# A change to a kernel

A Trainium2 kernel in raw Bass for eight cores. Each change is traced through the code before it is run; then its result is given, and at the end why.

## The inputs

From the reference program:

~~~python
kernel_name = 'mk_sandwich_d1_jaxref_1024_4a10fc'
def setup_inputs(seed: int = 0):
    np.random.seed(seed)
    _w = jnp.asarray
    def _L0_attn_setup():
        import jax, jax.numpy as jnp
        import numpy as np
        B, S, HID = (4, 1024, 1024)
        H, D = (16, 64)
        NEG_INF = -10000000000.0
        def rope_alternate(inputs, position, min_timescale=1.0, max_timescale=10000.0):
            d = inputs.shape[-1]
            half = d // 2
            fraction = 2.0 * jnp.arange(half, dtype=jnp.float32) / d
            timescale = min_timescale * (max_timescale / min_timescale) ** fraction
            sinusoid = position[:, :, None, None] / timescale
            sin, cos = (jnp.sin(sinusoid), jnp.cos(sinusoid))
            first, second = jnp.split(inputs, 2, axis=-1)
            return jnp.concatenate([(first * cos - second * sin).astype(inputs.dtype), (second * cos + first * sin).astype(inputs.dtype)], axis=-1)
        key = jax.random.key(seed)
        k1, k2, k3 = jax.random.split(key, 3)
        x = jax.random.normal(k1, (B, S, HID), dtype=jnp.float32)
        wqkv = jax.random.normal(k2, (HID, 3 * H * D), dtype=jnp.float32) * (1.0 / np.sqrt(HID))
        wo = jax.random.normal(k3, (H * D, HID), dtype=jnp.float32) * (1.0 / np.sqrt(H * D))
        return {'x': x, 'wqkv': wqkv, 'wo': wo}
    _L0_attn_in = _L0_attn_setup()
    def _L0_ffn_setup():
        import jax, jax.numpy as jnp
        import numpy as np
        HIDDEN = 1024
        INNER = 4096
        def _weight_quant(w):
            scale = 1.0 / jnp.clip(jnp.mean(jnp.abs(w)), 1e-05)
            wq = jnp.clip(jnp.round(w * scale), -1.0, 1.0) / scale
            return w + jax.lax.stop_gradient(wq - w)
        def _act_quant(x):
            scale = 127.0 / jnp.clip(jnp.max(jnp.abs(x), axis=-1, keepdims=True), 1e-05)
            xq = jnp.clip(jnp.round(x * scale), -128.0, 127.0) / scale
            return x + jax.lax.stop_gradient(xq - x)
        def _bitlinear(x, w):
            return jnp.einsum('bsi,oi->bso', _act_quant(x), _weight_quant(w))
        key = jax.random.key(seed)
        k0, k1, k2, k3 = jax.random.split(key, 4)
        x = jax.random.normal(k0, (4, 2048, HIDDEN), dtype=jnp.float32)
        w_gate = jax.random.normal(k1, (INNER, HIDDEN), dtype=jnp.float32) / np.sqrt(HIDDEN)
        w_up = jax.random.normal(k2, (INNER, HIDDEN), dtype=jnp.float32) / np.sqrt(HIDDEN)
        w_down = jax.random.normal(k3, (HIDDEN, INNER), dtype=jnp.float32) / np.sqrt(INNER)
        return {'x': x, 'w_gate': w_gate, 'w_up': w_up, 'w_down': w_down}
    _L0_ffn_in = _L0_ffn_setup()
    _d = {
        "L0_attn_x": _L0_attn_in["x"],
        "L0_attn_wqkv": _L0_attn_in["wqkv"],
        "L0_attn_wo": _L0_attn_in["wo"],
        "L0_ffn_w_gate": _L0_ffn_in["w_gate"],
        "L0_ffn_w_up": _L0_ffn_in["w_up"],
        "L0_ffn_w_down": _L0_ffn_in["w_down"],
    }
    _x0 = _d["L0_attn_x"]
    _d["L0_attn_x"] = jax.random.normal(jax.random.fold_in(jax.random.key(seed), 1), (4, 4096, 1024), dtype=_x0.dtype)
    del _x0
    return _d
~~~

## The kernel

This version passes the check below. Parts that the changes do not touch are left out, as marked.

~~~python
import numpy as np
import ml_dtypes
from contextlib import ExitStack
import concourse.bass as bass
import concourse.mybir as mybir
from concourse.bass_utils import run_bass_kernel_spmd
F32 = mybir.dt.float32
BF16 = mybir.dt.bfloat16
FP8 = mybir.dt.float8e4
AF = mybir.ActivationFunctionType
ALU = mybir.AluOpType
AX = mybir.AxisListType.X
B, S, DM, H, DH, INNER = 4, 4096, 1024, 16, 64, 4096
NT = 2048
NKB = S // 128
EPS = 1e-5
MAGIC = 12582912.0
PI = 3.14159274
C1 = 6.28125
C2 = 0.0019353071795864769
MASKED = -8e10
NCH = 8
NWT = 48
NWA = 24
NWB = 4 * (NWT - NWA)
FIRST = [(kind, j) for kind in "KVQ" for j in range(4)]
LATER = [(kind, j) for j in range(4) for kind in "KV"] + [("Q", j) for j in range(4)]
def units(c):
    return LATER if c else FIRST
def slot_of(c, kind, j):
    return units(c).index((kind, j)) % 3 * 1024
def before_unit(c, i):
    cc, ii = (c, i - 3) if i >= 3 else (c - 1, i + 9)
    if cc < 0:
        return None, 0
    kind, j = units(cc)[ii]
    return kind, 4 * cc + j + 1
M_ORDER = []
for h_ in range(H):
    for s_ in range(4):
        chunks = [(h_, 4 * s_ + j, c) for j in range(4)
                  for c in range((4 * s_ + j) // 2 + 1)]
        late = [(h_, s_ - 1, None)] if s_ else [(h_ - 1, 3, None)] if h_ else []
        M_ORDER += chunks[:4] + late + chunks[4:]
M_ORDER += [(H - 1, 3, None)]
NM = len(M_ORDER) // H
NG = 40
NB = 2 * NG
def rows_at(h, s_):
    return M_ORDER.index((h, s_, None)) + 1
def blocks_at(h):
    return M_ORDER.index((h, 0, 0)) if h < H else len(M_ORDER)
def key_block(u):
    h, r = divmod(u, NB)
    s_ = 0 if r < 8 else 1 if r < 24 else 2 if r < 48 else 3
    return h, s_, r - 4 * s_ * (s_ + 1)
COST = [0.0]
for u_ in range(NB):
    s_, kb_ = key_block(u_)[1:]
    COST.append(COST[-1] + (2.0 if kb_ < 8 * s_ else 2.25 - (kb_ // 2 - 4 * s_) / 2))
def maxima_at(u):
    h, s_, kb = key_block(u)
    if h == 0 and s_ < 3:
        a, b, r0, k = rows_at(0, s_), rows_at(0, s_ + 1), 4 * s_ * (s_ + 1), 8 * s_ + 8
    elif h == 0:
        a, b, r0, k = rows_at(0, 3), blocks_at(2), 48, 32
    else:
        a, b, r0, k = blocks_at(h + 1), blocks_at(h + 2), 0, NB
    done = (COST[u % NB] - COST[r0]) / (COST[r0 + k] - COST[r0])
    return a + int((b - a) * done)
def build_nc():
    nc = bass.Bass("TRN2", target_bir_lowering=False)
    es = ExitStack()
    x_h = nc.dram_tensor("xp", [S, DM], F32, kind="ExternalInput")
    wk_h = nc.dram_tensor("wk", [DM, DM], F32, kind="ExternalInput")
    wq_h = nc.dram_tensor("wq", [DM, DM], F32, kind="ExternalInput")
    wv_h = nc.dram_tensor("wv", [DM, DM], F32, kind="ExternalInput")
    wo_h = nc.dram_tensor("wo", [DM, DM], F32, kind="ExternalInput")
    wg_h = nc.dram_tensor("wgt", [DM, INNER], F32, kind="ExternalInput")
    wu_h = nc.dram_tensor("wut", [DM, INNER], F32, kind="ExternalInput")
    wd_h = nc.dram_tensor("wdt", [INNER, DM], F32, kind="ExternalInput")
    mask_h = nc.dram_tensor("masks", [128, 512], BF16, kind="ExternalInput")
    pos_h = nc.dram_tensor("pos", [128, 1024], F32, kind="ExternalInput")
    frac_h = nc.dram_tensor("frac", [128, 1], F32, kind="ExternalInput")
    idn_h = nc.dram_tensor("ident", [128, 128], BF16, kind="ExternalInput")
    zero_h = nc.dram_tensor("zeros", [2, NT], BF16, kind="ExternalInput")
    out_h = nc.dram_tensor("out", [NT, DM], F32, kind="ExternalOutput")
    kt_h = nc.dram_tensor("kt", [8 * 128, S], BF16, kind="Internal")
    qt_h = nc.dram_tensor("qt", [8 * 128, NT], BF16, kind="Internal")
    val_h = nc.dram_tensor("v", [128, NKB * 1040], BF16, kind="Internal")
    ls_h = nc.dram_tensor("ls", [H, NT], F32, kind="Internal")
    rl_h = nc.dram_tensor("rl", [H, NT], F32, kind="Internal")
    ws_h = nc.dram_tensor("ws", [128, 3], F32, kind="Internal")
    ctx_h = nc.dram_tensor("ctx", [128, 8 * NT], BF16, kind="Internal")
    w_in = [wg_h, wu_h, wd_h]
    esP = ExitStack()
    pj = esP.enter_context(nc.psum_tensor("pj", [128, 3072], F32))
    tp = [esP.enter_context(nc.psum_tensor("tp%d" % i, [128, 1024], BF16))
          for i in range(2)]
    esP.close()
    esP = ExitStack()
    sp = esP.enter_context(nc.psum_tensor("sp", [128, 1536], F32))
    acc = esP.enter_context(nc.psum_tensor("acc", [128, 1024], F32))
    mp = [esP.enter_context(nc.psum_tensor("mp%d" % i, [128, 512], F32))
          for i in range(3)]
    esP.close()
    esP = ExitStack()
    esP.enter_context(nc.psum_tensor("sp_acc", [128, 2560], F32))
    mt = [esP.enter_context(nc.psum_tensor("mt%d" % i, [128, 1024], BF16))
          for i in range(3)]
    esP.close()
    lp = es.enter_context(nc.psum_tensor("lp", [128, 2048], F32))
    cp = es.enter_context(nc.psum_tensor("cp", [128, 1024], F32))
    dp = es.enter_context(nc.psum_tensor("dp", [128, 1024], F32))
    def sbuf(stack, name, shape, dt):
        return stack.enter_context(nc.sbuf_tensor(name, shape, dt))
    idn = sbuf(es, "idn", [128, 128], BF16)
    msk = sbuf(es, "msk", [128, 512], BF16)
    wsum = sbuf(es, "wsum", [128, NWA + NWB], F32)
    wpt = sbuf(es, "wpt", [128, 4], F32)
    wal = sbuf(es, "wal", [128, 3 * 128], F32)
    wtot = sbuf(es, "wtot", [128, 4], F32)
    wsc = sbuf(es, "wsc", [128, 4], F32)
    wm = sbuf(es, "wm", [128, 4], F32)
    wm127 = sbuf(es, "wm127", [128, 4], F32)
    cc = sbuf(es, "cc", [128, 2], F32)
    esW = ExitStack()
    wt = sbuf(esW, "wt", [128, 2 * 2048], F32)
    esW.close()
    woS = sbuf(es, "woS", [128, 8 * 1024], BF16)
    esA = ExitStack()
    wvS = sbuf(esA, "wvS", [128, 8 * 1024], BF16)
    xin = sbuf(esA, "xin", [128, 4 * 1024], F32)
    xn = sbuf(esA, "xn", [128, 4 * 1024], BF16)
    xnT = sbuf(esA, "xnT", [128, 2 * 4096], BF16)
    cosT = sbuf(esA, "cosT", [128, S], F32)
    sinT = sbuf(esA, "sinT", [128, S], F32)
    t1 = sbuf(esA, "t1", [128, 1024], F32)
    t2 = sbuf(esA, "t2", [128, 1024], F32)
    pos = sbuf(esA, "pos_s", [128, 1024], F32)
    ang = sbuf(esA, "ang", [128, 2 * 1024], F32)
    trn = sbuf(esA, "trn", [128, 1024], F32)
    tq = sbuf(esA, "tq", [128, 1024], F32)
    tab = sbuf(esA, "tab", [128, 2 * 1024], F32)
    wkS = sbuf(esA, "wkS", [128, 8 * 1024], BF16)
    wqS = sbuf(esA, "wqS", [128, 8 * 1024], BF16)
    kst = sbuf(esA, "kst", [128, 4 * 1024], BF16)
    vst = sbuf(esA, "vst", [128, 2 * 1040], BF16)
    wab = sbuf(esA, "wab", [128, 2048], F32)
    frac = sbuf(esA, "frac_s", [128, 1], F32)
    inv = sbuf(esA, "inv", [128, 1], F32)
    bsa = sbuf(esA, "bsa", [128, 2 * 12], F32)
    mva = sbuf(esA, "mva", [128, 2 * 2], F32)
    rsa = sbuf(esA, "rsa", [128, 2 * 2], F32)
    esA.close()
    wgS = sbuf(es, "wgS", [128, 8 * 4096], FP8)
    wuS = sbuf(es, "wuS", [128, 8 * 4096], FP8)
    wdS = sbuf(es, "wdS", [128, 32 * 1024], FP8)
    w8S = [wgS, wuS, wdS]
    esB = ExitStack()
    kT = [sbuf(esB, "kT%d" % i, [128, S], BF16) for i in range(3)]
    qT = [sbuf(esB, "qT%d" % i, [128, NT], BF16) for i in range(3)]
    vP = [sbuf(esB, "vP%d" % i, [128, NKB * 130 + 64], BF16) for i in range(2)]
    pt = sbuf(esB, "pt", [128, 3 * 1024], BF16)
    st = [sbuf(esB, "st%d" % i, [128, NT], F32) for i in range(2)]
    lg = sbuf(esB, "lg", [128, 2 * 16], F32)
    rg = sbuf(esB, "rg", [128, 2 * 16], F32)
    wb = sbuf(esB, "wb", [128, 2 * 512], F32)
    rb = sbuf(esB, "rb", [64, NT], F32)
    cn = sbuf(esB, "cn", [64, NT], BF16)
    mc = sbuf(esB, "mc", [128, 32], F32)
    nm = sbuf(esB, "nm", [128, 4], F32)
# ... lines 173 to 200 left out
    def sem(name):
        return es.enter_context(nc.semaphore(name))
# ... lines 203 to 206 left out
    d_wk = [sem("d_wk%d" % i) for i in range(4)]
    d_wq = sem("d_wq")
    d_wv = sem("d_wv")
    d_x = [sem("d_x%d" % i) for i in range(4)]
    d_tab = [sem("d_tab%d" % i) for i in range(4)]
    d_ks = [sem("d_ks%d" % i) for i in range(4)]
    d_vs = [sem("d_vs0"), sem("d_vs1")]
    d_wt = [sem("d_wt0"), sem("d_wt1")]
    d_wu = [sem("d_wu0"), sem("d_wu1")]
    d_k = [sem("d_k%d" % i) for i in range(3)]
    d_v = [sem("d_v0"), sem("d_v1")]
    d_l = [sem("d_l0"), sem("d_l1")]
    d_lg = [sem("d_lg0"), sem("d_lg1")]
    d_wb = [sem("d_wb0"), sem("d_wb1")]
    d_wp = sem("d_wp")
    d_wa = sem("d_wa")
    d_rl = sem("d_rl")
    d_rb = sem("d_rb")
    d_ctx = sem("d_ctx")
    d_wo = sem("d_wo")
    d_ct = [sem("d_ct0"), sem("d_ct1")]
    d_xr = [sem("d_xr0"), sem("d_xr1")]
    d_xqT = sem("d_xqT")
    d_hqT = sem("d_hqT")
    d_out = [sem("d_out0"), sem("d_out1")]
    g_cst = sem("g_cst")
    g_ve = sem("g_ve")
    g_rs = sem("g_rs")
    g_kb = sem("g_kb")
    g_w8 = sem("g_w8")
    g_cn = sem("g_cn")
    g_r1 = sem("g_r1")
    g_r2 = sem("g_r2")
    g_r3 = sem("g_r3")
    s_inv = sem("s_inv")
    s_tab = sem("s_tab")
    s_ws = sem("s_ws")
    s_wb = sem("s_wb")
    s_xt = sem("s_xt")
    s_ve = sem("s_ve")
    s_exp = sem("s_exp")
    s_ev = sem("s_ev")
    s_silu = sem("s_silu")
    s_qt = sem("s_qt")
    v_red = sem("v_red")
    v_mv = sem("v_mv")
    v_xn = sem("v_xn")
    v_kr = sem("v_kr")
    v_qr = sem("v_qr")
    v_rot = sem("v_rot")
    v_wsum = sem("v_wsum")
    v_wsc = sem("v_wsc")
    v_m = sem("v_m")
    v_hl = sem("v_hl")
    v_rl = sem("v_rl")
    v_mv1 = sem("v_mv1")
    v_mv2 = sem("v_mv2")
# ... lines 264 to 284 left out
    def weight_src(n):
        wi, r = divmod(n, 16)
        if wi < 2:
            src = w_in[wi].ap()[(r // 2) * 128:(r // 2 + 1) * 128,
                                (r % 2) * 2048:(r % 2 + 1) * 2048]
        else:
            src = w_in[2].ap()[r * 256:(r + 1) * 256, :].rearrange(
                "(a p) f -> p a f", p=128)
        return src, wi, r * 2048
    def wt_half(n):
        if n < 32:
            return wt[:, (n % 2) * 2048:(n % 2 + 1) * 2048]
        return bass.AP(wt, (n % 2) * 2048, [[4096, 128], [1024, 2], [1, 1024]])
    def program_sync(e):
        e.dma_start(frac[:], frac_h.ap()).then_inc(d_frac, 16)
        e.dma_start(pos[:], pos_h.ap()).then_inc(d_pos, 16)
        e.dma_start(idn[:], idn_h.ap()).then_inc(d_idn, 16)
        def load_x(t):
            if t >= 4:
                e.wait_ge(v_xn, t - 3)
            e.dma_start(xin[:, (t % 4) * 1024:(t % 4 + 1) * 1024],
                        x_h.ap()[t * 128:(t + 1) * 128, :]
                        ).then_inc(d_x[t % 4], 16)
        def store_rot(n):
# ... lines 309 to 311 left out
            if r < 4:
                dst = bass.AP(kt_h, g * 256 * S + c * 512,
                              [[S, 128], [128 * S, 2], [1, 512]])
                src = bass.AP(kst, p * 1024, [[4096, 128], [512, 2], [1, 512]])
            else:
                dst = bass.AP(qt_h, g * 256 * NT + c * 256,
                              [[NT, 128], [128 * NT, 2], [1, 256]])
                src = bass.AP(kst, p * 1024, [[4096, 128], [512, 2], [1, 256]])
            e.dma_start(dst, src).then_inc(d_ks[p], 16)
        for t in range(8):
            load_x(t)
        e.dma_start(msk[:], mask_h.ap()).then_inc(d_msk, 16)
        for c in range(NCH):
            for r in range(8):
                store_rot(8 * c + r)
                if r < 4 and c + 2 < NCH:
                    load_x(4 * (c + 2) + r)
        for p in range(4):
            e.wait_ge(d_ks[p], 16 * 2 * NCH)
        def load_kq(h):
            g, j = divmod(h, 4)
            b = h % 3
            if h >= 3:
                e.wait_ge(t_pv, NB * (h - 2))
            for half in range(2):
                r0 = (2 * g + half) * 128 + j * 32
                e.dma_start(kT[b][half * 32:half * 32 + 32, :],
                            kt_h.ap()[r0:r0 + 32, :]).then_inc(d_k[b], 16)
                e.dma_start(qT[b][half * 32:half * 32 + 32, :],
                            qt_h.ap()[r0:r0 + 32, :]).then_inc(d_k[b], 16)
            if h >= 3:
                e.dma_start(qT[b][64:66, :], zero_h.ap()).then_inc(d_k[b], 16)
        def load_v(p):
            if p >= 2:
                e.wait_ge(t_pv, 2 * NB * (p - 1))
            e.dma_start(
                bass.AP(vP[p % 2], 0, [[NKB * 130 + 64, 128], [130, NKB], [1, 130]]),
                bass.AP(val_h, p * 130, [[NKB * 1040, 128], [1040, NKB], [1, 130]])
            ).then_inc(d_v[p % 2], 16)
        def sums(h, s_):
            e.wait_ge(s_ev, 4 * h + s_ + 1)
            e.dma_start(ls_h.ap()[h:h + 1, s_ * 512:(s_ + 1) * 512],
                        st[h % 2][64:65, s_ * 512:(s_ + 1) * 512]
                        ).then_inc(d_l[h % 2], 16)
        def load_sums(h):
            p = h % 2
            e.wait_ge(d_l[p], 64 * (h // 2 + 1))
            if h >= 2:
                e.wait_ge(v_rl, h - 1)
            e.dma_start(lg[:, p * 16:(p + 1) * 16],
                        bass.AP(ls_h, h * NT, [[16, 128], [1, 16]])
                        ).then_inc(d_lg[p], 16)
        def scale_sums(n):
            e.wait_ge(v_wsum, n + 1)
            e.dma_start(ws_h.ap(), wpt[:, 0:3]
                        ).then_inc(d_wp, 16)
            e.wait_ge(d_wp, 16 * (n + 1))
            e.dma_start(wal[:], bass.AP(ws_h, 0, [[0, 128], [1, 384]])
                        ).then_inc(d_wa, 16)
        def spread(h):
            e.wait_ge(v_rl, h + 1)
            e.dma_start(bass.AP(rl_h, h * NT, [[16, 128], [1, 16]]),
                        rg[:, (h % 2) * 16:(h % 2) * 16 + 16]
                        ).then_inc(d_rl, 16)
            e.wait_ge(d_rl, 16 * (h + 1))
            if h > 0:
                e.wait_ge(g_cn, h)
            e.dma_start(rb[:], bass.AP(rl_h, h * NT, [[0, 64], [1, NT]])
                        ).then_inc(d_rb, 16)
        def store_ctx(h):
            e.wait_ge(g_cn, h + 1)
            e.dma_start(ctx_h.ap()[(h % 2) * 64:(h % 2) * 64 + 64,
                                   (h // 2) * NT:(h // 2 + 1) * NT],
                        cn[:]).then_inc(d_ctx, 16)
        e.wait_ge(g_kb, 1)
        load_kq(0)
        e.wait_ge(t_q, 4 * NCH)
        load_kq(1)
        e.wait_ge(d_vs[0], 16 * 2 * NCH)
        e.wait_ge(d_vs[1], 16 * 2 * NCH)
        load_v(0)
        scale_sums(0)
        load_kq(2)
        load_v(1)
        for h in range(H):
            sums(h, 0)
            if h > 0:
                spread(h - 1)
            if h == 4:
                scale_sums(1)
            if h == 10:
                scale_sums(2)
            sums(h, 1)
            if h > 0:
                store_ctx(h - 1)
            sums(h, 2)
            sums(h, 3)
            load_sums(h)
            if h + 3 < H:
                load_kq(h + 3)
            if h % 2 == 1 and h // 2 + 2 < 8:
                load_v(h // 2 + 2)
        spread(H - 1)
        store_ctx(H - 1)
        e.wait_ge(d_ctx, 16 * H)
        def load_tile(ti):
            p = ti % 2
            e.dma_start(
                bass.AP(ctxS, p * 1024, [[2048, 128], [128, 8], [1, 128]]),
                bass.AP(ctx_h, ti * 128, [[8 * NT, 128], [NT, 8], [1, 128]])
            ).then_inc(d_ct[p], 16)
            e.dma_start(xr[:, p * 1024:(p + 1) * 1024],
                        x_h.ap()[ti * 256:ti * 256 + 128, :]
                        ).then_inc(d_xr[p], 16)
        load_tile(0)
        load_tile(1)
        for i in range(-1, 18):
# ... lines 429 to 441 left out
            if 0 <= k < 16:
                e.wait_ge(v_out, k + 1)
                e.dma_start(out_h.ap()[k * 128:(k + 1) * 128, :],
                            outb[:, (k % 2) * 1024:(k % 2 + 1) * 1024]
                            ).then_inc(d_out[k % 2], 16)
# ... lines 447 to 455 left out
        e.wait_ge(d_out[0], 16 * 8)
        e.wait_ge(d_out[1], 16 * 8)
    def program_gpsimd(e):
        e.memset(cc[:, 0:1], -0.5)
        e.memset(cc[:, 1:2], MAGIC)
        e.memset(bass.AP(vst, 64, [[2080, 128], [65, 32], [1, 1]]), 1.0)
        e.drain().then_inc(g_cst, 1)
        for g in range(4):
            e.dma_start(bass.AP(wkS, g * 256, [[8192, 128], [1024, 8], [1, 256]]),
                        wk_h.ap().rearrange("(a p) f -> p a f", p=128)
                        [:, :, g * 256:(g + 1) * 256]).then_inc(d_wk[g], 16)
        def load_wx(w, w_s, done):
            e.dma_start(bass.AP(w_s, 0, [[8192, 128], [1024, 8], [1, 1024]]),
                        w.ap().rearrange("(a p) f -> p a f", p=128)
                        ).then_inc(done, 16)
        load_wx(wv_h, wvS, d_wv)
        def rstd(n, mv, o, rs, done):
            e.tensor_scalar(rs[:, o + 1:o + 2], mv[:, o + 1:o + 2], EPS, None,
                            ALU.add).then_inc(g_ve, 1)
            e.wait_ge(g_ve, n + 1)
            e.tensor_tensor(rs[:, o:o + 1], rs[:, o + 1:o + 2], cc[:, 0:1],
                            ALU.pow).then_inc(done, 1)
        for t in range(4):
            e.wait_ge(v_mv, t + 1)
            rstd(t, mva, (t % 2) * 2, rsa, g_rs)
        load_wx(wq_h, wqS, d_wq)
        for g in range(4):
            e.wait_ge(d_tab[g], 16 * 8)
        e.drain()
        for b in range(3):
            e.memset(kT[b][64:128, :], 1.0)
        e.memset(qT[0][64:128, :], 0.0)
        e.drain().then_inc(g_kb, 1)
        for t in range(4, NKB):
            e.wait_ge(v_mv, t + 1)
            rstd(t, mva, (t % 2) * 2, rsa, g_rs)
        e.wait_ge(t_q, 4 * NCH)
        e.drain()
        for b in range(1, 3):
            e.memset(qT[b][64:128, :], 0.0)
        e.drain()
        for b in range(2):
            e.memset(vP[b][:, NKB * 130:NKB * 130 + 64], 0.0)
        e.memset(tri[:], 0.0)
        e.drain().then_inc(g_kb, 1)
        e.wait_ge(v_rot, 8 * NCH)
        e.wait_ge(s_ve, NKB)
        for p in range(4):
            e.wait_ge(d_ks[p], 16 * 2 * NCH)
        e.wait_ge(d_vs[0], 16 * 2 * NCH)
        e.wait_ge(d_vs[1], 16 * 2 * NCH)
        e.wait_ge(s_ws, NWA)
        def load_w(n):
            src = weight_src(n)[0]
            e.dma_start(wt_half(n), src).then_inc(d_wu[n % 2], 16)
        def ternary(n):
            src, wi, o = weight_src(n)
            e.wait_ge(d_wu[n % 2], 16 * (n // 2 + 1))
            w = [wt[:, i:i + 512] for i in range((n % 2) * 2048,
                                                 (n % 2) * 2048 + 2048, 512)]
            for i in range(4):
                e.tensor_scalar(w[i], w[i], wsc[:, wi:wi + 1], MAGIC,
                                ALU.mult, ALU.add)
            e.drain()
            for i in range(4):
                e.tensor_scalar(w[i], w[i], MAGIC + 1.0, MAGIC - 1.0, ALU.min,
                                ALU.max)
            e.drain()
# ... lines 524 to 526 left out
            for i in range(4):
                x = e.tensor_copy(w8S[wi][:, o + i * 512:o + (i + 1) * 512],
                                  w[i], saturate=False)
            x.then_inc(g_w8, 1)
            e.drain()
            if n + 2 < NWT:
                load_w(n + 2)
        def divide(h):
            e.wait_ge(d_rb, 16 * (h + 1))
            if h > 0:
                e.wait_ge(d_ctx, 16 * h)
            for i in range(0, NT, 512):
                x = e.tensor_tensor(cn[:, i:i + 512], st[h % 2][0:64, i:i + 512],
                                    rb[:, i:i + 512], ALU.mult)
            x.then_inc(g_cn, 1)
            e.drain()
# ... lines 543 to 555 left out
        e.dma_start(bass.AP(woS, 0, [[8192, 128], [1024, 8], [1, 1024]]),
                    wo_h.ap().rearrange("(p r) f -> r p f", r=128)
                    ).then_inc(d_wo, 16)
        divide(H - 1)
# ... lines 560 to 579 left out
    def program_scalar(e):
        def load_w(n):
            if n >= 2:
                e.wait_ge(s_ws, n - 1)
            e.dma_start(wt_half(n), weight_src(n)[0]).then_inc(d_wt[n % 2], 16)
        def weight_sum(n):
            e.wait_ge(d_wt[n % 2], 16 * (n // 2 + 1))
            e.drain()
            e.activation(wab[:], wt[:, (n % 2) * 2048:(n % 2 + 1) * 2048],
                         AF.Abs, accum_out=wsum[:, n:n + 1]).then_inc(s_ws, 1)
            if n + 2 < NWA:
                load_w(n + 2)
        def turned(t):
            c, j = divmod(t, 4)
            e.wait_ge(t_tp, t + 1)
            if c >= 2:
                e.wait_ge(t_q, 4 * (c - 1))
            e.activation(
                bass.AP(xnT, (c % 2) * 4096 + j * 128,
                        [[8192, 128], [512, 8], [1, 128]]),
                bass.AP(tp[t % 2], 0, [[1024, 128], [128, 8], [1, 128]]),
                AF.Copy).then_inc(s_xt, 1)
        def store_v(t):
            p = t % 2
            e.wait_ge(s_ve, t + 1)
            e.dma_start(val_h.ap()[:, t * 1040:(t + 1) * 1040],
                        vst[:, p * 1040:(p + 1) * 1040]).then_inc(d_vs[p], 16)
        def values(t):
            p, j = t % 2, t % 4
            e.wait_ge(t_v, t + 1)
            if t >= 2:
                e.wait_ge(d_vs[p], 16 * (t // 2))
            e.activation(
                bass.AP(vst, p * 1040, [[2080, 128], [65, 16], [1, 64]]),
                bass.AP(pj, slot_of(t // 4, "V", j),
                        [[3072, 128], [64, 16], [1, 64]]),
                AF.Copy).then_inc(s_ve, 1)
        e.wait_ge(d_frac, 16)
        e.activation(inv[:], frac[:], AF.Exp,
                     scale=-9.210340371976184).then_inc(s_inv, 1)
        for i in range(2):
# ... lines 621 to 635 left out
        for c in range(NCH):
            for i, (kind, j) in enumerate(units(c)):
                if kind == "V":
                    t = 4 * c + j
                    values(t)
                    if t > 0:
                        store_v(t - 1)
                if i in (3, 5, 7, 9) and c + 1 < NCH:
                    turned(4 * c + 4 + (i - 3) // 2)
                if i in (1, 5, 8, 10) and 1 <= c <= 6:
                    weight_sum(4 * (c - 1) + (1, 5, 8, 10).index(i))
            if c == 0:
# ... lines 648 to 650 left out
        def evacuate(h, s_):
            e.wait_ge(t_pv, NB * h + 4 * (s_ + 1) * (s_ + 2))
            if h >= 2:
                e.wait_ge(g_cn, h - 1)
            e.activation(st[h % 2][0:65, s_ * 512:(s_ + 1) * 512],
                         acc[0:65, s_ % 2 * 512:s_ % 2 * 512 + 512],
                         AF.Copy).then_inc(s_ev, 1)
        e.wait_ge(d_vs[0], 16 * 2 * NCH)
        e.wait_ge(d_vs[1], 16 * 2 * NCH)
        def load_wb(x):
            n, q = NWA + x // 4, x % 4
            src = weight_src(n)[0]
            src = src[:, q * 512:(q + 1) * 512] if n < 32 else \
                src[:, q // 2, q % 2 * 512:q % 2 * 512 + 512]
            e.dma_start(wb[:, x % 2 * 512:x % 2 * 512 + 512], src
                        ).then_inc(d_wb[x % 2], 16)
        def piece_sum(x):
            if x > 0:
                e.wait_ge(s_wb, x)
            if x + 1 < NWB:
                load_wb(x + 1)
            e.wait_ge(d_wb[x % 2], 16 * (x // 2 + 1))
            w = wb[:, x % 2 * 512:x % 2 * 512 + 512]
            e.activation(w, w, AF.Abs, accum_out=wsum[:, NWA + x:NWA + x + 1]
                         ).then_inc(s_wb, 1)
# ... lines 676 to 679 left out
        for u in range(NB * H):
            h, s_, kb = key_block(u)
            o = max(0, kb // 2 - 4 * s_) * 128
            e.wait_ge(t_qk, u + 1)
            if u >= 6:
                e.wait_ge(t_pv, u - 5)
            e.activation(pt[:, u % 6 * 512 + o:u % 6 * 512 + 512],
                         sp[:, u % 3 * 512 + o:u % 3 * 512 + 512],
                         AF.Exp, scale=0.125).then_inc(s_exp, 1)
            if kb == 3 and u > 3:
                evacuate(h if s_ else h - 1, (s_ - 1) % 4)
            if u % 8 == 1 and u // 8 < NWB:
                piece_sum(u // 8)
        evacuate(H - 1, 3)
# ... lines 694 to 709 left out
    def program_vector(e):
        def stats(t):
            p = t % 2
            x = (t % 4) * 1024
            e.wait_ge(d_x[t % 4], 16 * (t // 4 + 1))
            e.bn_stats(bsa[:, p * 12:p * 12 + 6], xin[:, x:x + 512])
            e.bn_stats(bsa[:, p * 12 + 6:p * 12 + 12],
                       xin[:, x + 512:x + 1024])
            if t >= 2:
                e.wait_ge(g_rs, t - 1)
            e.drain()
            e.bn_aggr(mva[:, p * 2:p * 2 + 2],
                      bsa[:, p * 12:p * 12 + 12]).then_inc(v_mv, 1)
        def normalise(t):
            p = t % 2
            x = (t % 4) * 1024
            e.wait_ge(g_rs, t + 1)
            if t >= 4:
                e.wait_ge(t_tp, t - 3)
            e.tensor_scalar(xn[:, x:x + 1024], xin[:, x:x + 1024],
                            mva[:, p * 2:p * 2 + 1], rsa[:, p * 2:p * 2 + 1],
                            ALU.subtract, ALU.mult).then_inc(v_xn, 1)
        def rotate(c, r):
            n, p = 8 * c + r, r % 4
            j = r % 4
            b = slot_of(c, "K" if r < 4 else "Q", j)
            if r < 4:
                e.wait_ge(t_k, 4 * c + j + 1)
# ... lines 738 to 743 left out
                b = bass.AP(t2, 0, [[1024, 128], [512, 2], [1, 512]])
            else:
                e.wait_ge(t_q, 4 * c + j + 1)
                w, read = 256, v_qr
# ... lines 748 to 792 left out
        for c in range(NCH):
            for r in range(8):
                if c + 1 < NCH and r < 4:
                    stats(4 * (c + 1) + r)
                if c % 2 == 0 and r == 0:
                    e.wait_ge(d_tab[c // 2], 16 * 8)
                rotate(c, r)
                if c + 1 < NCH and r < 4:
                    normalise(4 * (c + 1) + r)
        def weight_scales(n):
            e.wait_ge(d_wa, 16 * (n + 1))
            e.reduce_sum(wtot[:, n:n + 1],
                         bass.AP(wal, n, [[384, 128], [1, 1], [3, 128]]),
                         axis=AX)
            e.drain()
            e.tensor_scalar(wm[:, n:n + 1], wtot[:, n:n + 1], 1.0 / (INNER * DM),
                            1e-5, ALU.mult, ALU.max)
            e.drain()
            e.reciprocal(wsc[:, n:n + 1], wm[:, n:n + 1])
            e.tensor_scalar(wm127[:, n:n + 1], wm[:, n:n + 1], 1.0 / 127.0, None,
                            ALU.mult)
            e.drain().then_inc(v_wsc, 1)
        def partition_sums(n):
            a, b = ((0, 16), (16, 56), (56, 120))[n]
            e.reduce_sum(wpt[:, n:n + 1], wsum[:, a:b], axis=AX)
            e.drain().then_inc(v_wsum, 1)
        e.wait_ge(s_ws, NWA)
        partition_sums(0)
        e.wait_ge(g_kb, 2)
        def reciprocals(h):
            p = h % 2
            e.wait_ge(d_lg[p], 16 * (h // 2 + 1))
            if h >= 2:
                e.wait_ge(d_rl, 16 * (h - 1))
            e.reciprocal(rg[:, p * 16:(p + 1) * 16],
                         lg[:, p * 16:(p + 1) * 16]).then_inc(v_rl, 1)
        for n, (h, i, c) in enumerate(M_ORDER):
            e.wait_ge(t_m, n + 1)
            if c is None:
                e.tensor_copy(qT[h % 3][64:66, i * 512:(i + 1) * 512],
                              mt[n % 3][64:66, 0:512]).then_inc(v_m, 1)
            else:
                j, s_ = i % 4, i // 4
                w = 512 if i % 2 or c < i // 2 else 256
                if i % 4 == 0 and c == 0:
                    e.drain()
                e.reduce_max(mc[:, j * 8 + c:j * 8 + c + 1],
                             mp[n % 3][:, 0:w], axis=AX).then_inc(v_m, 1)
                if j == 3 and c == i // 2:
                    e.drain()
                    for a in range(2):
                        e.reduce_max(
                            nm[:, 2 * a:2 * a + 2],
                            bass.AP(mc, 16 * a, [[32, 128], [8, 2],
                                                 [1, 2 * s_ + 1 + a]]),
                            axis=AX, negate=True)
                    e.drain()
                    e.tensor_copy(bass.AP(tri, 64, [[264, 128], [66, 4]]),
# ... lines 851 to 866 left out
            if n == blocks_at(11) + 56:
                weight_scales(2)
            if h >= 2 and n == blocks_at(h) + 24:
                reciprocals(h - 2)
        reciprocals(H - 2)
        reciprocals(H - 1)
        e.wait_ge(d_ctx, 16 * H)
        def stats_of(src, o, bs, mv, done):
            e.bn_stats(bs[:, 0:6], src[:, o:o + 512])
            e.bn_stats(bs[:, 6:12], src[:, o + 512:o + 1024])
            e.drain()
            e.bn_aggr(mv[:], bs[:]).then_inc(done, 1)
        def front1(j):
            e.wait_ge(t_o, j + 1)
            stats_of(cp, 0, bs1, mv1, v_mv1)
        def front2(j):
            o = (j % 4) * 1024
            x1 = x1b[:, o:o + 1024]
            e.wait_ge(g_r1, j + 1)
            e.tensor_scalar(x1, cp[:], mv1[:, 0:1], rs1[:, 0:1],
                            ALU.subtract, ALU.mult).then_inc(v_or, 1)
            e.wait_ge(d_xr[j % 2], 16 * (j // 2 + 1))
            e.drain()
            e.tensor_add(x1, x1, xr[:, (j % 2) * 1024:(j % 2 + 1) * 1024]
                         ).then_inc(v_x1, 1)
            e.drain()
            stats_of(x1b, o, bs2, mv2, v_mv2)
        def front3(j):
# ... lines 895 to 899 left out
            e.drain()
            e.reduce_max(qs[:, 0:1], zb[:], axis=AX,
                         apply_absolute_value=True)
            e.drain()
            e.tensor_scalar(qs[:, 1:2], qs[:, 0:1], 1e-5, None, ALU.max)
# ... lines 905 to 918 left out
        def last1(k):
            e.wait_ge(t_dn, k + 1)
            stats_of(dp, 0, bs3, mv3, v_mv3)
        def last2(k):
            po = (k % 2) * 1024
            e.wait_ge(g_r3, k + 1)
            if k >= 2:
                e.wait_ge(d_out[k % 2], 16 * (k // 2))
            ob = outb[:, po:po + 1024]
            e.tensor_scalar(ob, dp[:], mv3[:, 0:1], rs3[:, 0:1],
                            ALU.subtract, ALU.mult).then_inc(v_dr, 1)
            e.drain()
            e.tensor_add(ob, ob, x1b[:, (k % 4) * 1024:(k % 4 + 1) * 1024]
                         ).then_inc(v_out, 1)
        def h_chunk(i, c):
            x, pa = 8 * i + c, c % 2
            s0 = (i % 2) * 2
            e.wait_ge(t_u, x + 1)
            e.wait_ge(s_silu, x + 1)
            e.scalar_tensor_tensor(
                hbuf[:, c * 512:(c + 1) * 512],
                lp[:, 1024 + pa * 512:1024 + (pa + 1) * 512],
                sgu[:, s0 + 1:s0 + 2], sgb[:, pa * 512:(pa + 1) * 512],
                ALU.mult, ALU.mult).then_inc(v_h, 1)
        def h_max(half):
            e.drain()
            e.reduce_max(hs[:, half:half + 1],
                         hbuf[:, half * 2048:(half + 1) * 2048], axis=AX,
                         apply_absolute_value=True)
        def h_quant(i):
            o = (i % 4) * 2
# ... lines 950 to 998 left out
    def program_tensor(e):
        def turn(t):
            e.wait_ge(v_xn, t + 1)
            if t >= 2:
                e.wait_ge(s_xt, t - 1)
            for k in range(8):
                o = (t % 4) * 1024 + k * 128
                i = e.transpose(tp[t % 2][:, k * 128:(k + 1) * 128],
                                xn[:, o:o + 128], idn[:])
            i.then_inc(t_tp, 1)
        def project(w, rhs, o, col, width):
            for k in range(8):
                i = e.matmul(pj[:, o:o + width],
                             w[:, k * 1024 + col:k * 1024 + col + 128],
                             rhs(k), start=(k == 0), stop=(k == 7))
            return i
# ... lines 1015 to 1017 left out
        for c in range(NCH):
            x0 = (c % 2) * 4096
            e.wait_ge(s_xt, 4 * (c + 1))
            def all_tokens(k):
                return xnT[:, x0 + k * 512:x0 + (k + 1) * 512]
            def own_tokens(k):
                return bass.AP(xnT, x0 + k * 512,
                               [[8192, 128], [256, 2], [1, 128]])
            def keys(g, o):
                if c == 0:
                    e.wait_ge(d_wk[g], 16)
                for half in range(2):
                    i = project(wkS, all_tokens, o + half * 512,
                                g * 256 + half * 128, 512)
                i.then_inc(t_k, 1)
            def queries(g, o):
                if c == 0 and g == 0:
                    e.wait_ge(d_wq, 16)
                for half in range(2):
                    i = project(wqS, own_tokens, o + half * 512,
                                g * 256 + half * 128, 256)
                i.then_inc(t_q, 1)
            def values(j, o):
                if c == 0 and j == 0:
                    e.wait_ge(d_wv, 16)
                for half in range(2):
                    for k in range(8):
                        i = e.matmul(
                            pj[:, o + half * 512:o + (half + 1) * 512],
                            xnT[:, x0 + k * 512 + j * 128:
                                x0 + k * 512 + (j + 1) * 128],
                            wvS[:, k * 1024 + half * 512:
                                k * 1024 + (half + 1) * 512],
                            start=(k == 0), stop=(k == 7))
                i.then_inc(t_v, 1)
            for i, (kind, j) in enumerate(units(c)):
                user, count = before_unit(c, i)
                if user == "K":
                    e.wait_ge(v_kr, count)
                elif user == "Q":
                    e.wait_ge(v_qr, count)
                elif user == "V":
                    e.wait_ge(s_ve, count)
                if kind == "K":
                    keys(j, i % 3 * 1024)
                elif kind == "Q":
                    queries(j, i % 3 * 1024)
                else:
                    values(j, i % 3 * 1024)
                if i in (3, 5, 7, 9) and c + 1 < NCH:
                    turn(4 * c + 4 + (i - 3) // 2)
        e.wait_ge(s_ve, NKB)
        e.wait_ge(v_kr, 4 * NCH)
        e.wait_ge(v_qr, 4 * NCH)
        e.wait_ge(d_msk, 16)
        e.wait_ge(g_kb, 2)
        def maxima(n):
            h, i, c = M_ORDER[n]
            k, q = kT[h % 3], qT[h % 3]
            if n >= 3:
                e.wait_ge(v_m, n - 2)
            if c is None:
                e.wait_ge(v_hl, 4 * h + i + 1)
                for j in range(4):
                    x = e.transpose(mt[n % 3][0:66, j * 128:(j + 1) * 128],
                                    tri[:, j * 66:(j + 1) * 66], idn[:])
                x.then_inc(t_m, 1)
                return
            if i == 0:
                e.wait_ge(d_k[h % 3], 80 * (h // 3) + 64)
            last = c == i // 2
            w = 512 if i % 2 or not last else 256
            x = e.matmul(mp[n % 3][:, 0:w], q[:, i * 128:(i + 1) * 128],
                         k[:, c * 512:c * 512 + w], start=True,
                         stop=not last)
            if last:
                x = e.matmul(mp[n % 3][:, w - 256:w], idn[:], msk[:, 256:512],
                             start=False, stop=True)
            x.then_inc(t_m, 1)
        def scores(u):
            h, s_, kb = key_block(u)
            k, q = kT[h % 3], qT[h % 3]
            j = max(0, kb // 2 - 4 * s_)
            if kb == 0:
                e.wait_ge(v_m, rows_at(h, s_))
            if u >= 3:
                e.wait_ge(s_exp, u - 2)
            o = u % 3 * 512
            x = e.matmul(sp[:, o + j * 128:o + 512],
                         k[:, kb * 128:(kb + 1) * 128],
                         q[:, s_ * 512 + j * 128:(s_ + 1) * 512],
                         start=True, stop=kb < 8 * s_)
            if kb >= 8 * s_:
                a = kb % 2
                x = e.matmul(sp[:, o + j * 128:o + (j + 1) * 128], idn[:],
                             msk[:, a * 128:(a + 1) * 128], start=False,
                             stop=True)
            x.then_inc(t_qk, 1)
        def context(u):
            h, s_, kb = key_block(u)
            o = max(0, kb // 2 - 4 * s_) * 128
            if kb == 0 and h % 2 == 0 and s_ == 0:
                e.wait_ge(d_v[h // 2 % 2], 16 * (h // 4 + 1))
            if kb == 0 and 4 * h + s_ >= 2:
                e.wait_ge(s_ev, 4 * h + s_ - 1)
            e.wait_ge(s_exp, u + 1)
            vo = kb * 130 + (h % 2) * 65
            ao, po = s_ % 2 * 512, u % 6 * 512
            x = e.matmul(acc[:, ao + o:ao + 512], vP[h // 2 % 2][:, vo:vo + 128],
                         pt[:, po + o:po + 512], start=(kb == 0),
                         stop=(kb == 8 * s_ + 7))
            x.then_inc(t_pv, 1)
        for n in range(maxima_at(0)):
            maxima(n)
        scores(0)
        for u in range(1, NB * H + 2):
            if u < NB * H:
                if key_block(u)[2] == 0:
                    for n in range(maxima_at(u - 1), maxima_at(u)):
                        maxima(n)
                    scores(u)
                else:
                    scores(u)
                    for n in range(maxima_at(u - 1), maxima_at(u)):
                        maxima(n)
# ... lines 1143 to 1146 left out
        def out_proj(ti):
            e.wait_ge(d_ct[ti % 2], 16 * (ti // 2 + 1))
            if ti > 0:
                e.wait_ge(v_or, ti)
            for ni in range(2):
                for p in range(8):
                    o = (ti % 2) * 1024 + p * 128
                    i = e.matmul(
                        cp[:, ni * 512:(ni + 1) * 512], ctxS[:, o:o + 128],
                        woS[:, p * 1024 + ni * 512:p * 1024 + (ni + 1) * 512],
                        start=(p == 0), stop=(p == 7))
            i.then_inc(t_o, 1)
# ... lines 1159 to 1192 left out
            if ti > 0:
                down(ti - 1)
        down(15)
    with nc.Block() as block:
        @block.sync
        def _(sync):
            program_sync(sync)
        @block.gpsimd
        def _(gpsimd):
            program_gpsimd(gpsimd)
        @block.vector
        def _(vector):
            program_vector(vector)
        @block.scalar
        def _(scalar):
            program_scalar(scalar)
        @block.tensor
        def _(tensor):
            program_tensor(tensor)
    return nc
def _host_inputs(core, x, wk, wq, wv, wo, wg, wu, wd):
    b, par = core // 2, core % 2
    tiles = np.array([[2 * i + par, 2 * i + 1 - par] for i in range(16)])
    own = (tiles[:, 0:1] * 128 + np.arange(128)[None, :]).reshape(-1)
    both = (tiles.reshape(-1)[:, None] * 128
            + np.arange(128)[None, :]).reshape(-1)
    kq = np.arange(128)
    m_own = np.where(kq[:, None] <= kq[None, :], 0.0, MASKED)
    m_other = np.full((128, 128), 0.0 if par else MASKED)
    masks = np.concatenate([m_own, m_other, m_own.T, m_other.T], axis=1)
    masks = np.ascontiguousarray(masks.astype(np.float32)).astype(
        ml_dtypes.bfloat16)
    pos = both.astype(np.float32).reshape(4, 1, 1024)
    pos = np.ascontiguousarray(
        np.broadcast_to(pos, (4, 32, 1024)).reshape(128, 1024))
    frac = np.ascontiguousarray(
        np.tile(2.0 * np.arange(32) / 64.0, 4).astype(np.float32)[:, None])
    ident = np.eye(128, dtype=np.float32).astype(ml_dtypes.bfloat16)
    zeros = np.zeros((2, NT), dtype=np.float32).astype(ml_dtypes.bfloat16)
    return dict(xp=np.ascontiguousarray(x[b][both]), wk=wk, wq=wq, wv=wv,
                wo=wo, wgt=wg, wut=wu, wdt=wd, masks=masks, pos=pos,
                frac=frac, ident=ident, zeros=zeros), own
def kernel(L0_attn_x, L0_attn_wqkv, L0_attn_wo, L0_ffn_w_gate, L0_ffn_w_up,
           L0_ffn_w_down):
    x = np.ascontiguousarray(np.asarray(L0_attn_x, dtype=np.float32))
    wqkv = np.asarray(L0_attn_wqkv, dtype=np.float32)
    wo = np.ascontiguousarray(np.asarray(L0_attn_wo, dtype=np.float32))
    wg = np.ascontiguousarray(np.asarray(L0_ffn_w_gate, dtype=np.float32).T)
    wu = np.ascontiguousarray(np.asarray(L0_ffn_w_up, dtype=np.float32).T)
    wd = np.ascontiguousarray(np.asarray(L0_ffn_w_down, dtype=np.float32).T)
    def by_quads(w):
        w = w.reshape(DM, 4, 4, 2, 32).transpose(0, 1, 3, 2, 4)
        return np.ascontiguousarray(w.reshape(DM, DM))
    wq = by_quads(wqkv[:, 0:1024])
    wk = by_quads(wqkv[:, 1024:2048])
    wv = np.ascontiguousarray(wqkv[:, 2048:3072])
    nc = build_nc()
    in_maps, rowmaps = [], []
    for core in range(8):
        im, rows = _host_inputs(core, x, wk, wq, wv, wo, wg, wu, wd)
        in_maps.append(im)
        rowmaps.append(rows)
    res = run_bass_kernel_spmd(nc, in_maps, core_ids=list(range(8)))
    out = np.empty((B, S, DM), dtype=np.float32)
    for core in range(8):
        b = core // 2
        out[b][rowmaps[core]] = np.asarray(res.results[core]["out"],
                                           dtype=np.float32)
    return out
~~~

## The check

Each version is built for the chip and then run in the instruction-level simulator with its race detector on. The run must end, and the outputs must be finite and agree with the reference within bounds. A version can fail by a data race, a semaphore race, a deadlock, NaN or inf, wrong values, a read of memory that it has not written, or a refusal by the build. The simulator fills memory that was never written with NaN and refuses most reads of bytes that still belong to an earlier tile.

## Change 1, to the kernel above

~~~diff
--- before.py
+++ after.py
@@ -79,11 +79,12 @@
     wg_h = nc.dram_tensor("wgt", [DM, INNER], F32, kind="ExternalInput")
     wu_h = nc.dram_tensor("wut", [DM, INNER], F32, kind="ExternalInput")
     wd_h = nc.dram_tensor("wdt", [INNER, DM], F32, kind="ExternalInput")
-    mask_h = nc.dram_tensor("masks", [128, 512], BF16, kind="ExternalInput")
+    mask_h = nc.dram_tensor("masks", [128, 256], BF16, kind="ExternalInput")
     pos_h = nc.dram_tensor("pos", [128, 1024], F32, kind="ExternalInput")
     frac_h = nc.dram_tensor("frac", [128, 1], F32, kind="ExternalInput")
     idn_h = nc.dram_tensor("ident", [128, 128], BF16, kind="ExternalInput")
-    zero_h = nc.dram_tensor("zeros", [2, NT], BF16, kind="ExternalInput")
+    krow_h = nc.dram_tensor("krow", [64, S], BF16, kind="ExternalInput")
+    qrow_h = nc.dram_tensor("qrow", [64, NT], BF16, kind="ExternalInput")
     out_h = nc.dram_tensor("out", [NT, DM], F32, kind="ExternalOutput")
     kt_h = nc.dram_tensor("kt", [8 * 128, S], BF16, kind="Internal")
     qt_h = nc.dram_tensor("qt", [8 * 128, NT], BF16, kind="Internal")
@@ -115,7 +116,7 @@
     def sbuf(stack, name, shape, dt):
         return stack.enter_context(nc.sbuf_tensor(name, shape, dt))
     idn = sbuf(es, "idn", [128, 128], BF16)
-    msk = sbuf(es, "msk", [128, 512], BF16)
+    msk = sbuf(es, "msk", [128, 256], BF16)
     wsum = sbuf(es, "wsum", [128, NWA + NWB], F32)
     wpt = sbuf(es, "wpt", [128, 4], F32)
     wal = sbuf(es, "wal", [128, 3 * 128], F32)
@@ -232,6 +233,8 @@
     g_cst = sem("g_cst")
     g_ve = sem("g_ve")
     g_rs = sem("g_rs")
+    d_row = sem("d_row")
+    d_rw2 = sem("d_rw2")
     g_kb = sem("g_kb")
     g_w8 = sem("g_w8")
     g_cn = sem("g_cn")
@@ -340,7 +343,7 @@
                 e.dma_start(qT[b][half * 32:half * 32 + 32, :],
                             qt_h.ap()[r0:r0 + 32, :]).then_inc(d_k[b], 16)
             if h >= 3:
-                e.dma_start(qT[b][64:66, :], zero_h.ap()).then_inc(d_k[b], 16)
+                e.dma_start(qT[b][64:66, :], qrow_h.ap()[0:2, :]).then_inc(d_k[b], 16)
         def load_v(p):
             if p >= 2:
                 e.wait_ge(t_pv, 2 * NB * (p - 1))
@@ -383,7 +386,7 @@
             e.dma_start(ctx_h.ap()[(h % 2) * 64:(h % 2) * 64 + 64,
                                    (h // 2) * NT:(h // 2 + 1) * NT],
                         cn[:]).then_inc(d_ctx, 16)
-        e.wait_ge(g_kb, 1)
+        e.wait_ge(d_row, 16 * 4)
         load_kq(0)
         e.wait_ge(t_q, 4 * NCH)
         load_kq(1)
@@ -481,18 +484,15 @@
         load_wx(wq_h, wqS, d_wq)
         for g in range(4):
             e.wait_ge(d_tab[g], 16 * 8)
-        e.drain()
         for b in range(3):
-            e.memset(kT[b][64:128, :], 1.0)
-        e.memset(qT[0][64:128, :], 0.0)
-        e.drain().then_inc(g_kb, 1)
+            e.dma_start(kT[b][64:128, :], krow_h.ap()).then_inc(d_row, 16)
+        e.dma_start(qT[0][64:128, :], qrow_h.ap()).then_inc(d_row, 16)
         for t in range(4, NKB):
             e.wait_ge(v_mv, t + 1)
             rstd(t, mva, (t % 2) * 2, rsa, g_rs)
         e.wait_ge(t_q, 4 * NCH)
-        e.drain()
         for b in range(1, 3):
-            e.memset(qT[b][64:128, :], 0.0)
+            e.dma_start(qT[b][64:128, :], qrow_h.ap()).then_inc(d_rw2, 16)
         e.drain()
         for b in range(2):
             e.memset(vP[b][:, NKB * 130:NKB * 130 + 64], 0.0)
@@ -818,7 +818,9 @@
             e.drain().then_inc(v_wsum, 1)
         e.wait_ge(s_ws, NWA)
         partition_sums(0)
-        e.wait_ge(g_kb, 2)
+        e.wait_ge(g_kb, 1)
+        e.wait_ge(d_row, 16 * 4)
+        e.wait_ge(d_rw2, 16 * 2)
         def reciprocals(h):
             p = h % 2
             e.wait_ge(d_lg[p], 16 * (h // 2 + 1))
@@ -1070,7 +1072,9 @@
         e.wait_ge(v_kr, 4 * NCH)
         e.wait_ge(v_qr, 4 * NCH)
         e.wait_ge(d_msk, 16)
-        e.wait_ge(g_kb, 2)
+        e.wait_ge(g_kb, 1)
+        e.wait_ge(d_row, 16 * 4)
+        e.wait_ge(d_rw2, 16 * 2)
         def maxima(n):
             h, i, c = M_ORDER[n]
             k, q = kT[h % 3], qT[h % 3]
@@ -1091,7 +1095,7 @@
                          k[:, c * 512:c * 512 + w], start=True,
                          stop=not last)
             if last:
-                x = e.matmul(mp[n % 3][:, w - 256:w], idn[:], msk[:, 256:512],
+                x = e.matmul(mp[n % 3][:, w - 256:w - 128], idn[:], msk[:, 128:256],
                              start=False, stop=True)
             x.then_inc(t_m, 1)
         def scores(u):
@@ -1106,12 +1110,10 @@
             x = e.matmul(sp[:, o + j * 128:o + 512],
                          k[:, kb * 128:(kb + 1) * 128],
                          q[:, s_ * 512 + j * 128:(s_ + 1) * 512],
-                         start=True, stop=kb < 8 * s_)
-            if kb >= 8 * s_:
-                a = kb % 2
+                         start=True, stop=kb < 8 * s_ or kb % 2 == 1)
+            if kb >= 8 * s_ and kb % 2 == 0:
                 x = e.matmul(sp[:, o + j * 128:o + (j + 1) * 128], idn[:],
-                             msk[:, a * 128:(a + 1) * 128], start=False,
-                             stop=True)
+                             msk[:, 0:128], start=False, stop=True)
             x.then_inc(t_qk, 1)
         def context(u):
             h, s_, kb = key_block(u)
@@ -1218,8 +1220,15 @@
             + np.arange(128)[None, :]).reshape(-1)
     kq = np.arange(128)
     m_own = np.where(kq[:, None] <= kq[None, :], 0.0, MASKED)
-    m_other = np.full((128, 128), 0.0 if par else MASKED)
-    masks = np.concatenate([m_own, m_other, m_own.T, m_other.T], axis=1)
+    krow = np.zeros((64, 16, 2, 128), dtype=np.float32)
+    qrow = np.zeros((64, 16, 128), dtype=np.float32)
+    krow[0:2] = 1.0
+    for t in range(16):
+        krow[2 + t, t, 1] = 1.0
+        qrow[2 + t, t] = 0.0 if par else MASKED
+    krow = krow.reshape(64, S).astype(ml_dtypes.bfloat16)
+    qrow = qrow.reshape(64, NT).astype(ml_dtypes.bfloat16)
+    masks = np.concatenate([m_own, m_own.T], axis=1)
     masks = np.ascontiguousarray(masks.astype(np.float32)).astype(
         ml_dtypes.bfloat16)
     pos = both.astype(np.float32).reshape(4, 1, 1024)
@@ -1228,10 +1237,9 @@
     frac = np.ascontiguousarray(
         np.tile(2.0 * np.arange(32) / 64.0, 4).astype(np.float32)[:, None])
     ident = np.eye(128, dtype=np.float32).astype(ml_dtypes.bfloat16)
-    zeros = np.zeros((2, NT), dtype=np.float32).astype(ml_dtypes.bfloat16)
     return dict(xp=np.ascontiguousarray(x[b][both]), wk=wk, wq=wq, wv=wv,
                 wo=wo, wgt=wg, wut=wu, wdt=wd, masks=masks, pos=pos,
-                frac=frac, ident=ident, zeros=zeros), own
+                frac=frac, ident=ident, krow=krow, qrow=qrow), own
 def kernel(L0_attn_x, L0_attn_wqkv, L0_attn_wo, L0_ffn_w_gate, L0_ffn_w_up,
            L0_ffn_w_down):
     x = np.ascontiguousarray(np.asarray(L0_attn_x, dtype=np.float32))
~~~

### Trace

1. Hunks in order.
 - `masks` shrinks to [128, 256]. `zeros` goes; `krow` [64, S] and `qrow` [64, NT] arrive. SBUF `msk` shrinks to 256 columns.
 - New semaphores `d_row` and `d_rw2`.
 - `load_kq` takes its two zero rows from `qrow_h.ap()[0:2, :]`.
 - Sync waits `d_row` 64 in place of `g_kb` 1.
 - GpSimd: memsets of `kT[b][64:128]` and `qT[b][64:128]` become DMAs; two drains and one `g_kb` increment go.
 - Vector and tensor wait `g_kb` 1, `d_row` 64 and `d_rw2` 32.
 - `maxima` adds a 128-column mask; `scores` adds a mask only for even `kb`.
 - Host builds `krow`, `qrow` and a two-part `masks`.

2. Shapes. `krow.reshape(64, S)`: 16·2·128 = 4096. `qrow.reshape(64, NT)`: 16·128 = 2048. `kT[b][64:128, :]` is [64, 4096] BF16 and `qT[b][64:128, :]` is [64, 2048] BF16. Source and destination dtypes agree, so nothing casts. Rows are contiguous. `masks` concatenates two 128-wide parts, matching `msk[:]`. The returned dict has every new name, and no printed line still reads `zero_h`.

3. Does the extra row carry the removed mask? `krow[2 + t, t, 1] = 1.0` marks key block 2t+1. `qrow[2 + t, t]` is 0 for par 1 and MASKED for par 0 over query tile t. Their product over the contraction is MASKED exactly where query tile t meets block 2t+1, otherwise 0. Host ordering `[2*i+par, 2*i+1-par]` makes block 2i+1 the other tile, so this is the old `m_other`. The largest row index is 17, within 64.

4. `scores` by hand.
 - s_=0, kb=0: j=0, even and diagonal, so the `msk[:, 0:128]` own mask is added.
 - kb=1: j=0, columns 0:512. Query tile 0 gets MASKED through row 66; tiles 1 to 3 hold zero in that row. `stop` is true and `x` is the single matmul, which increments `t_qk`.
 - s_=1, kb=3 (below 8): key row 2+1 is nonzero only for query tile 1, while the queries are tiles 4 to 7; nothing is added.
 - s_=3, kb=31: j=3, tile 15, columns 384:512, masked through row 2+15.
 The results match the old masks.

5. `maxima` by hand.
 - i=0, c=0: w=256; own mask at 0:128 from `msk[:, 128:256]` = `m_own.T`, and columns 128:256 are block 1, masked by the row.
 - i=5, c=2: w=512, keys 1024:1536 are blocks 8 to 11. Own block 10 sits at 256:384 = w-256:w-128, and block 11 takes row 2+5. Blocks 8 and 9 use row 2+4, zero for query tile 5.
 - i=15, c=7: blocks 28 to 31; own 30 at 256:384, and 31 by the row.
 Every row keeps its own diagonal key, so its maximum is finite.

6. Accumulation. The mask matmul now covers a subset of the first matmul's columns with `start=False`, following that group's `start=True` in the same bank. The Trainium skill's PSUM page says a later matmul without the first flag adds where the bit is set, and the first matmul set those columns' bits. The uncovered columns keep their finished product. The `t_m` increment hangs on the last matmul, and the TensorE page says matmuls complete in program order, so the reader sees both.

7. Do rows 64 and 65 still work? `krow[0:2] = 1.0`, and `qrow[0:2]` is zero since the fill starts at row 2. Vector writes `qT[h % 3][64:66]` only. For h ≥ 3 `load_kq` rewrites rows 0:64 and 64:66, so rows 66:82 persist across heads. `kT` rows 64:128 are never rewritten in printed lines. Rows 82:128 are zero on both sides, hence finite. The `d_k` totals keep 64 for h<3 and 80 for each reload: h=3 waits 80+64 = 144.

8. Do the early DMAs hit live bytes? Relative to the start of `wgS`/`wvS`: `wvS` 16K, `xin` 32K, `xn` 40K, `xnT` 56K, `cosT` 72K, `sinT` 88K, `t1` 92K, `t2` 96K, `pos` 100K, `ang` 108K, `trn` 112K, `tq` 116K, `tab` 124K, `wkS` 140K. The three fp8 weights take 96K, so `kT` occupies 96K to 120K and `qT[0]` 120K to 124K: exactly `pos` through `tab`. `t2` is not touched. GpSimd issues these DMAs after all four `d_tab[g]` reach 128, the same guard the memsets had. The angle code is left out, so its finer ordering cannot be read; the printed guard on it is unchanged. Shrinking `msk` moves everything after it by 512 bytes uniformly, so the overlaps stay.

9. `qT[1]`, `qT[2]` lie at 124K to 132K, inside `wkS`. Their DMAs follow `e.wait_ge(t_q, 4 * NCH)`. `LATER` puts Q units last, so the 32nd `t_q` follows every key projection in TensorE order, and `wkS` is finished.

10. Do the removed drains expose anything? Before the first DMAs GpSimd ran `cc` and `vst` memsets (drained), `rstd` on `rsa`, and weight-load DMAs. None of these writes `kT` or `qT` bytes. Before the second set only `rstd` ran. The DMA sources are external inputs. The remaining drain, `vP` and `tri` memsets, then `drain().then_inc(g_kb, 1)`, still cover the later zeros.

11. Semaphores. `d_row` receives four DMAs, 64 in all; all three waiters ask for 64. `d_rw2` receives two, 32 in all, and waiters ask for 32. Full totals avoid the partial-count trap of the Trainium skill's DMA page. `g_kb` now rises once, after the `vP`/`tri` memsets; the printed waiters ask for 1. Scalar and GpSimd lines partly left out might wait on `g_kb`; the printed lines show none.

12. Ordering for readers and writers. Tensor waits both row semaphores before any `maxima`. Vector waits both before its first `qT` write. Sync's `load_kq(0)` follows `d_row` 64, which completes after `d_tab`, so rows 0:64 are safe over `pos` and `ang`. `load_kq(1)` and `load_kq(2)` follow `t_q` 32 and touch rows disjoint from the row DMAs. The h=3 write of `qT[0][64:66]` follows `t_pv` 80, after tensor passed all waits.

13. Deadlock question: tensor's wait on `d_rw2` needs `t_q` 32, already issued earlier on tensor; sync's wait on `d_row` needs only the tables. No cycle appears.

14. Weighing. No fault follows from the printed lines. The riskiest access is the asynchronous DMA into `qT[1:3][64:128]` over `wkS`, closed by `e.wait_ge(t_q, 4 * NCH)` before issue and `e.wait_ge(d_rw2, 16 * 2)` before tensor and vector use it. The forecast is a pass, with remaining doubt in the left-out lines.

Verdict before the run: it passes the check (chance of passing: 88 in 100).

### Result

The version passed the check.

## Why change 1 passed

A near version failed with a semaphore race:

~~~text
SemaphoreRace: SP (I-242) waits for semaphore $156 d_row >= 64, which can be met by Pool (I-962) (incremented it to 16), Pool (I-963) (incremented it to 32), Pool (I-964) (incremented it to 48), Pool (I-965) (incremented it to 64) and also by Pool (I-964) (incremented it to 48), Pool (I-965) (incremented it to 64), Pool (I-1079) (incremented it to 80), Pool (I-1080) (incremented it to 96): on hardware the wait may pass after either.
~~~

From that version to this one:

~~~diff
--- before.py
+++ after.py
@@ -235,4 +235,5 @@
     g_rs = sem("g_rs")
     d_row = sem("d_row")
+    d_rw2 = sem("d_rw2")
     g_kb = sem("g_kb")
     g_w8 = sem("g_w8")
@@ -492,5 +493,5 @@
         e.wait_ge(t_q, 4 * NCH)
         for b in range(1, 3):
-            e.dma_start(qT[b][64:128, :], qrow_h.ap()).then_inc(d_row, 16)
+            e.dma_start(qT[b][64:128, :], qrow_h.ap()).then_inc(d_rw2, 16)
         e.drain()
         for b in range(2):
@@ -819,5 +820,6 @@
         partition_sums(0)
         e.wait_ge(g_kb, 1)
-        e.wait_ge(d_row, 16 * 6)
+        e.wait_ge(d_row, 16 * 4)
+        e.wait_ge(d_rw2, 16 * 2)
         def reciprocals(h):
             p = h % 2
@@ -1072,5 +1074,6 @@
         e.wait_ge(d_msk, 16)
         e.wait_ge(g_kb, 1)
-        e.wait_ge(d_row, 16 * 6)
+        e.wait_ge(d_row, 16 * 4)
+        e.wait_ge(d_rw2, 16 * 2)
         def maxima(n):
             h, i, c = M_ORDER[n]
~~~

The most fragile place is the count on which SP, Vector and Tensor wait for asynchronous row DMAs from Pool. Here `d_row` gets only the four DMAs to `kT[0..2]` and `qT[0]`, 4 × 16 = 64, and each waiter asks for 64. The two later DMAs, to `qT[1]` and `qT[2]`, count on `d_rw2`, 2 × 16 = 32, so 64 on `d_row` can only mean all four.

The near version put all six on `d_row`, 96 in all, while SP still waited for 64. Pool never waits for the first four before issuing the last two. SP gets there only after its `d_ks` waits, by which time `t_q` can have reached 32 and released the later pair. The message names both sets: I-962 to I-965, or I-964, I-965, I-1079 and I-1080. The Vector and Tensor waits for 96 needed every DMA.

The deciding rule is in the message and agrees with the Trainium skill's DMA page, where DMAs in flight on one semaphore can fill each other's counts. In the printed near-version lines SP then writes rows 0:64, which the row DMAs do not touch, and Vector and Tensor still wait for 96, so harm on the chip is unlikely (not run).

The trace in hindsight. The forecast was right. Step 11 decided it: four DMAs make 64, two make 32, each waited for in full.

Step 1, "two drains and one `g_kb` increment go": three drains go, one of them carrying the increment. Step 5, "Blocks 8 and 9 use row 2+4": only block 9 has a one there. Step 10, "None of these writes `kT` or `qT` bytes": the `wkS` loads cover `qT[1]` and `qT[2]`; `d_wk` waits before `t_q` 32 order them. Step 13, "needs only the tables": Pool also waits for `v_mv` up to 4 first.

Step 8 leaned on left-out angle code and step 11 on partly left-out Scalar and Pool lines; the pass settles both for the simulator.

To carry over. When memsets become DMAs issued in two groups, check for each wait whether a later group's increments on the same semaphore could fill its count while an earlier DMA is unfinished.
